# A change to a kernel

A Trainium2 kernel in raw Bass. Each change is traced through the code before it is run; then its result is given, and at the end why.

## The inputs

From the reference program:

~~~python
kernel_name = 'mk_lm_tower_d1_tok_ids1024_r4_e8c4a8'
~~~

The reference program's inputs, by name, type and shape:

~~~text
x: int32 [1, 2048]
L0_tok_weight: float32 [32000, 256]
L0_attn_w_cq: float32 [256, 96]
L0_attn_g_qnorm: float32 [96]
L0_attn_w_dq_nope: float32 [96, 512]
L0_attn_w_dq_rope: float32 [96, 1024]
L0_attn_w_ckv: float32 [256, 32]
L0_attn_g_kvnorm: float32 [32]
L0_attn_w_dk_nope: float32 [32, 512]
L0_attn_w_dv: float32 [32, 512]
L0_attn_w_krope: float32 [256, 64]
L0_attn_w_imp: float32 [256, 1]
L0_attn_w_selk: float32 [256, 1536]
L0_attn_w_selv: float32 [256, 512]
L0_attn_w_wink: float32 [256, 1536]
L0_attn_w_winv: float32 [256, 512]
L0_attn_w_gate: float32 [256, 3]
L0_attn_w_proj: float32 [512, 256]
L0_ffn_router_w: float32 [8, 256]
L0_ffn_w_gate: float32 [8, 512, 256]
L0_ffn_w_up: float32 [8, 512, 256]
L0_ffn_w_down: float32 [8, 256, 512]
~~~

## The kernel

This version passes the check below. Parts that the changes do not touch are left out, as marked.

~~~python
from contextlib import ExitStack
import concourse.bass as bass
from concourse import mybir
F32 = mybir.dt.float32
F32R = mybir.dt.float32r
BF16 = mybir.dt.bfloat16
I32 = mybir.dt.int32
ALU = mybir.AluOpType
ACT = mybir.ActivationFunctionType
AX = mybir.AxisListType
P = 128
T = 2048
C = 256
NT = T // P
KC = C // P
H = 16
NOPE, ROPE, HALF = 32, 64, 32
DQK = NOPE + ROPE
# ... lines 19 to 22 left out
SCALE = float(DQK) ** -0.5
MASKED = -1.0e30
CH = 512
NJ = T // CH
WINDOW, SELECT, LATENT = 0, 1, 2
NB = 3
GATE = {LATENT: 0, SELECT: 1, WINDOW: 2}
QA = DQK + NB
# ... lines 31 to 36 left out
NTL = (2 * T + E * (TOK - 1)) // TOK
# ... lines 38 to 41 left out
        self.eng, self.sem, self.base, self.n, self.after = eng, sem, base, 0, after
# ... lines 43 to 59 left out
def embed(nc, g, a, x, weight):
    ROWS = VOCAB // P
    NCHUNK, BUF = 16, 4
# ... lines 63 to 65 left out
    with ExitStack() as ctx:
# ... lines 67 to 69 left out
        part = tile("abs_part", [P, 2 * NCHUNK])
# ... lines 71 to 107 left out
        def _(pool):
            pool.dma_start(idx[:], x.rearrange("o (t p) -> p (o t)", p=P)).then_inc(s["idx"], 16)
            cst = Count(pool, s["const"])
            cst.add(nc.gpsimd.memset(g.ones[:], 1.0))
# ... lines 112 to 131 left out
            kw = wkw[:].rearrange("p k g n -> p g k n")
            nc.gpsimd.tensor_copy(wq_s[:, :, 0, :], wq[:]).then_inc(s["ws"], 1)
            nc.gpsimd.tensor_copy(wkw_s[:, :, 0], kw).then_inc(s["ws"], 1)
# ... lines 135 to 137 left out
            nc.gpsimd.tensor_tensor(wkw_s[:, :, 1], kw, wkw_s[:, :, 0].bitcast(F32), ALU.subtract).then_inc(s["ws"], 1)
        @block.scalar
        def _(act):
            for n in range(NCHUNK):
# ... lines 142 to 144 left out
                nc.scalar.activation(junk[:], wbuf[:, n % BUF, 0:SPLIT], ACT.Abs,
                                     accum_out=part[:, n:n + 1]).then_inc(s["act"], 1)
# ... lines 147 to 157 left out
        def _(pe):
            pe.wait_ge(s["const"], 1)
            pe.wait_ge(s["scale"], 1)
            nc.tensor.matmul(pt[:, 0:1], g.ones[:], tot[:], start=True, stop=True).then_inc(s["pe"], 1)
        @block.vector
        def _(dve):
            for n in range(NCHUNK):
                dve.wait_ge(ld[n % BUF], 16 * (n // BUF + 1))
                nc.vector.tensor_reduce(part[:, NCHUNK + n:NCHUNK + n + 1], wbuf[:, n % BUF, SPLIT:W], axis=AX.X,
# ... lines 167 to 170 left out
            nc.vector.tensor_reduce(tot[:], part[:], axis=AX.X, op=ALU.add).then_inc(s["scale"], 1)
# ... lines 172 to 188 left out
            nc.vector.tensor_tensor(g.U[:], rows[:], tsum[:].unsqueeze(2).to_broadcast([P, NT, C]),
# ... lines 190 to 201 left out
def project(nc, g, a):
    with ExitStack() as ctx:
        tile = lambda n, s, d=F32: ctx.enter_context(nc.sbuf_tensor(n, s, d))
        uT = tile("uT", [P, KC, T], F32R)
        lat_hi, lat_lo = tile("lat_hi", [P, T], F32R), tile("lat_lo", [P, T], F32R)
        cos, sin, cos_a, sin_a = (tile(n, [P, T]) for n in ("cos", "sin", "cos_a", "sin_a"))
# ... lines 208 to 217 left out
        srow = tile("score_row", [P, T])
        junk = tile("rank_junk", [P, T], BF16)
        before = tile("before", [P, P], BF16)
# ... lines 221 to 232 left out
        def _(sp):
# ... lines 234 to 240 left out
            sp.dma_start(cos_a[:], g.row_dram[0:1, :].to_broadcast([P, T])).then_inc(s["arld"], 16)
# ... lines 242 to 244 left out
            sp.dma_start(srow[:], g.row_dram[1:2, :].to_broadcast([P, T])).then_inc(s["row"], 16)
# ... lines 246 to 249 left out
            for j in range(NJ):
                for n, tab in enumerate((cos_a, sin_a)):
# ... lines 252 to 261 left out
            for j in range(NJ):
                sp.wait_ge(s["klo"], j + 1)
                for n, half in enumerate((kr_hi, kr_lo)):
                    sp.dma_start(g.kr_dram[n, :, j * CH:(j + 1) * CH], half[:, j % 2, :].bitcast(F32)).then_inc(s[f"kst{j % 2}"], 16)
            sp.wait_ge(s["llo"], NJ)
            for j in range(NJ):
                for n, half in enumerate((lat_hi, lat_lo)):
                    sp.dma_start(g.lat_dram[j, :, n * CH:(n + 1) * CH], half[0:QL, j * CH:(j + 1) * CH].bitcast(F32)).then_inc(s["ust"], 16)
            for n in range(NT // VG, 2 * NT // VG):
                store_values(n)
            for n in range(NG * NJ):
# ... lines 273 to 275 left out
                for i, half in enumerate((kn_hi, kn_lo)):
                    sp.dma_start(g.kn_dram[i, m * P:(m + 1) * P, j * CH:(j + 1) * CH], half[:, n % 3, :].bitcast(F32)).then_inc(s[f"nst{n % 3}"], 16)
# ... lines 278 to 284 left out
        def _(pool):
            pool.dma_start(cos[:], a["cos4"]).then_inc(s["tab"], 16)
            pool.dma_start(sin[:], a["sin4"]).then_inc(s["tab"], 16)
            pool.dma_start(gains[:, 0:QL], a["g_qnorm"].rearrange("(o n) -> o n", o=1).to_broadcast([P, QL])).then_inc(s["gain"], 16)
            pool.dma_start(gains[:, QL:P], a["g_kvnorm"].rearrange("(o n) -> o n", o=1).to_broadcast([P, KVL])).then_inc(s["gain"], 16)
# ... lines 290 to 313 left out
        def _(pe):
# ... lines 315 to 346 left out
            for t in range(NT):
                last = nc.tensor.matmul(bank[7][:, 0:3], g.ones[:], g.sm[:, t, GATE0:GATE0 + 3], start=(t == 0), stop=(t == NT - 1))
# ... lines 349 to 370 left out
            for t in range(NT):
                free_bank(NT + t)
                for n, (l, w) in enumerate(((lat_hi, wd_hi), (lat_hi, wd_lo), (lat_lo, wd_hi))):
                    last = nc.tensor.matmul(bank[t % 4][:], l[QL:P, t * P:(t + 1) * P], w[QL:P, 0, :], start=(n == 0), stop=(n == 2))
                last.then_inc(s["vps"], 1)
            for k in range(NG * NJ):
                m, j = divmod(k, NJ)
                free_bank(2 * NT + k)
                for n, (w, l) in enumerate(((wd_hi, lat_hi), (wd_hi, lat_lo), (wd_lo, lat_hi))):
# ... lines 380 to 382 left out
        def _(act):
            act.wait_ge(s["w"], 80)
            nc.scalar.copy(wsm_hi[:], wsm[:]).then_inc(s["whi"], 1)
            for n in range(0, 8, 2):
# ... lines 387 to 390 left out
                nc.scalar.copy(uT[:, kc, j * CH:(j + 1) * CH], bank[n % 4][:]).then_inc(s["ut"], 1)
# ... lines 392 to 395 left out
            nc.scalar.copy(wv_hi[:], wv[:]).then_inc(s["whi"], 1)
            nc.scalar.copy(wd_hi[QL:P], wd[QL:P]).then_inc(s["whi"], 1)
# ... lines 398 to 412 left out
            for j in range(NJ):
# ... lines 414 to 416 left out
                nc.scalar.copy(kr_hi[:, j % 2, :], full[:]).then_inc(s["khi"], 1)
            for j in range(NJ):
                act.wait_ge(s["lt"], j + 1)
                nc.scalar.copy(lat_hi[:, j * CH:(j + 1) * CH], bank[j % 2][:]).then_inc(s["lhi"], 1)
            for n in range(NT, 2 * NT):
                values(n)
            for k in range(NG * NJ):
# ... lines 424 to 426 left out
                nc.scalar.copy(vf[:, n % 3, :], bank[n % 4][:]).then_inc(s["vf"], 1)
                if k >= 3:
                    act.wait_ge(s[f"nst{k % 3}"], 32 * (k // 3))
                nc.scalar.copy(kn_hi[:, k % 3, :], bank[n % 4][:]).then_inc(s["vhi"], 1)
        @block.vector
        def _(dve):
# ... lines 433 to 459 left out
            v.add(nc.vector.tensor_tensor(lat[:, :, 0:QL], g.sm[:, :, 0:QL], ss[:, 0, :].unsqueeze(2).to_broadcast([P, NT, QL]), ALU.mult))
            v.add(nc.vector.tensor_tensor(lat[:, :, QL:P], g.sm[:, :, QL:P], ss[:, 1, :].unsqueeze(2).to_broadcast([P, NT, KVL]), ALU.mult))
            dve.wait_ge(s["gain"], 32)
            v.wait()
            nc.vector.tensor_tensor(lat[:], lat[:], gains[:].unsqueeze(1).to_broadcast([P, NT, P]), ALU.mult).then_inc(s["lat"], 1)
            dve.wait_ge(s["gt"], 1)
            v.add(nc.vector.tensor_scalar(g.gates[:], bank[7][:, 0:3], 1.0 / T, None, ALU.mult))
# ... lines 467 to 486 left out
            for t in range(NT):
# ... lines 488 to 490 left out
                v.add(nc.vector.tensor_scalar(junk[:, n:T], srow[:, n:T], sc, None, ALU.is_gt, ALU.add, accum_out=g.ranks[:, 0, t:t + 1]))
# ... lines 492 to 498 left out
def select(nc, g, a):
    with ExitStack() as ctx:
# ... lines 501 to 510 left out
        wk = tile("wselk", [P, KC, H * DQK])
        wv = tile("wselv", [P, KC, H * DV])
        ktm = tile("ks_tok", [KEEP, H, DQK])
        krt = tile("ks_rot", [KEEP, H, DQK])
# ... lines 515 to 517 left out
        khi = tile("ks_hi_all", [QA, H, P], F32R)
        klo = tile("ks_lo_all", [DQK, H, P], F32R)
# ... lines 520 to 522 left out
        s = {k: ctx.enter_context(nc.semaphore("s_" + k)) for k in
             ("w", "t", "p", "v", "flag", "run", "pos", "hot", "sel", "selc", "ks", "rope", "kt", "khi", "klo", "vsc", "vone", "st", "ge", "gx", "c1")}
        block = ctx.enter_context(nc.Block())
        @block.sync
        def _(sp):
# ... lines 528 to 533 left out
            sp.dma_start(g.ks_dram[:, 0:QA, :].rearrange("h r k -> r h k"), khi[:].bitcast(F32)).then_inc(s["st"], 16)
            sp.wait_ge(s["klo"], 4)
            sp.dma_start(g.ks_dram[:, QA:QA + DQK, :].rearrange("h r k -> r h k"), klo[:].bitcast(F32)).then_inc(s["st"], 16)
            sp.wait_ge(s["st"], 32)
        @block.gpsimd
        def _(pool):
# ... lines 540 to 551 left out
            c1.add(nc.gpsimd.memset(g.onehot[DQK:QA, :], 0.0))
            c1.wait()
            c1.add(nc.gpsimd.affine_select(out=g.onehot[DQK:QA, :], in_=g.onehot[DQK:QA, :], compare_op=ALU.not_equal, fill=1.0,
                                           base=0, pattern=[[-1, NB]], channel_multiplier=1))
            c1.wait()
            c1.add(nc.gpsimd.tensor_copy(khi[DQK:QA, :, :].rearrange("r h k -> r (h k)"),
                                         g.onehot[DQK:QA, SELECT:SELECT + 1].to_broadcast([NB, H * P])))
# ... lines 559 to 561 left out
        def _(pe):
# ... lines 563 to 566 left out
            nc.tensor.matmul(bank[0][:, 0:NT], g.ones[:], run[:], start=False, stop=True).then_inc(s["pos"], 1)
# ... lines 568 to 574 left out
            for n in range(4):
# ... lines 576 to 578 left out
                last.then_inc(s["ks"], 1)
            pe.wait_ge(s["rope"], 1)
            for h in range(H):
                last = nc.tensor.transpose(bank[h // 8][0:DQK, (h % 8) * KEEP:(h % 8 + 1) * KEEP], krt[:, h, :], g.ident[0:KEEP, 0:KEEP])
            last.then_inc(s["kt"], 1)
        @block.scalar
        def _(act):
            act.wait_ge(s["ge"], 1)
            nc.scalar.activation(gm[:, 2:5], g.gates[:], ACT.Exp, bias=gm[:, 0:1], accum_out=gm[:, 1:2]).then_inc(s["gx"], 1)
            act.wait_ge(s["ks"], 4)
            for r in range(0, P, KEEP):
                nc.scalar.copy(vs[r:r + KEEP], bank[6][0:KEEP, :].rearrange("p (h d) -> p h d", h=H)).then_inc(s["vsc"], 1)
            act.wait_ge(s["vsc"], 2)
            act.wait_ge(s["vone"], 1)
            nc.scalar.copy(g.v_one[:, :, DV:2 * DV], vs[:]).then_inc(s["vone"], 1)
            act.wait_ge(s["kt"], 1)
            act.wait_ge(s["c1"], 2)
            for n in range(2):
                for r in range(0, P, KEEP):
                    nc.scalar.copy(khi[0:DQK, 8 * n:8 * n + 8, r:r + KEEP], bank[n][0:DQK, :].rearrange("p (h k) -> p h k", h=8)).then_inc(s["khi"], 1)
        @block.vector
        def _(dve):
# ... lines 601 to 628 left out
            dve.wait_ge(s["ks"], 3)
# ... lines 630 to 633 left out
            x1, x2 = ktm[:, :, NOPE:NOPE + HALF], ktm[:, :, NOPE + HALF:DQK]
            cb = ck[:].unsqueeze(1).to_broadcast([KEEP, H, HALF])
            sbc = sk[:].unsqueeze(1).to_broadcast([KEEP, H, HALF])
# ... lines 637 to 640 left out
            v.add(nc.vector.tensor_copy(krt[:, :, 0:NOPE], ktm[:, :, 0:NOPE]))
            v.wait()
            v.add(nc.vector.tensor_tensor(krt[:, :, NOPE:NOPE + HALF], kt1[:], kt2[:], ALU.subtract))
            nc.vector.tensor_tensor(krt[:, :, NOPE + HALF:DQK], kt3[:], kt4[:], ALU.add).then_inc(s["rope"], 1)
            for n in range(2):
                dve.wait_ge(s["khi"], 2 * n + 2)
                for r in range(0, P, KEEP):
                    nc.vector.tensor_tensor(klo[:, 8 * n:8 * n + 8, r:r + KEEP], bank[n][0:DQK, :].rearrange("p (h k) -> p h k", h=8),
                                            khi[0:DQK, 8 * n:8 * n + 8, r:r + KEEP].bitcast(F32), ALU.subtract).then_inc(s["klo"], 1)
# ... lines 650 to 657 left out
def units():
    w = [row(WINDOW, j) for j in range(NJ)]
    w[1].insert(3, (SELECT, 0, 0))
    w[2].insert(6, (SELECT, 1, 0))
    w[3].insert(11, (SELECT, 3, 0))
    w[3].insert(5, (SELECT, 2, 0))
    return [u for r in w for u in r] + [u for j in range(NJ) for u in row(LATENT, j)]
UNITS = units()
NU = len(UNITS)
HU = UNITS.index((LATENT, 0, 0))
ORDER = (WINDOW, LATENT, SELECT)
LAST_UNIT = {b: max(i for i, u in enumerate(UNITS) if u[0] == b) for b in ORDER}
def outputs():
    first, last = {}, {}
    for i, (b, j, k) in enumerate(UNITS):
        first.setdefault((b, j), i)
        last[b, j] = i
    done = {o: n for n, o in enumerate(sorted(last, key=last.get))}
    late = sorted(last, key=last.get)[-2:]
    owner = {0: (late[0], -1), 1: (late[1], -1)}
    ends = lambda x: last[x[0]] + NU * x[1]
    bank, before = {}, {}
# ... lines 680 to 683 left out
        owner[n] = (o, 0)
    assert [owner[n][0] for n in (0, 1)] == late
    return done, {i: o for o, i in last.items()}, bank, before
DONE, ENDS, BANK, BEFORE = outputs()
PARTS = ("nope", "x1", "x2")
def max_tasks(h, b, js):
    if b == SELECT:
        return [("max", h, b, q, 0) for q in range(2)]
    return [("max", h, b, q, c) for j in js for q in range(4 * j, 4 * j + 4) for c in range(q // 4 + 1)]
def prep_tasks(g, j):
    return [("prep", g, what, j, part) for what in ("q", "kw") for part in range(3)]
def schedule():
    first = [t for j in range(NJ) for t in prep_tasks(0, j)] + max_tasks(0, SELECT, None) + max_tasks(0, WINDOW, range(NJ)) + [("neg", 0, 1)]
    at = {}
    def spread(h, tasks, lo, hi):
        for n, t in enumerate(tasks):
            at.setdefault((h, lo + n * (hi - lo) // len(tasks)), []).append(t)
    for h in range(H):
        if h + 4 < H:
            spread(h, prep_tasks(h // 4 + 1, h % 4), 1, 19)
# ... lines 704 to 710 stand in the diff
ALL_X = FIRST + [t for h in range(H) for i in range(NU) for t in AT.get((h, i), ())]
XN = {t: n for n, t in enumerate(ALL_X)}
NX = 3
PREP = [t for t in ALL_X if t[0] == "prep"]
OUTS = {t: n for n, t in enumerate(("out", g, what, j, r) for g in range(NG) for j in range(NJ) for what in ("q", "kw") for r in range(3))}
NO = 3
LAST_MAX = {(t[1], t[2]): XN[t] for t in ALL_X if t[0] == "max"}
XP = {t: n for n, t in enumerate(PREP)}
NEG = {t: n for n, t in enumerate(t for t in ALL_X if t[0] == "neg")}
PIN = [(g, j) for g in range(NG) for j in range(NJ)]
# ... lines 721 to 736 stand in the diff
        vals = {b: tile(n, [P, NT, P], F32R) for b, n in ((WINDOW, "v_win"), (LATENT, "v_lat"))}
        p_hi, p_lo = tile("p_hi", [P, SLOTS, CH], F32R), tile("p_lo", [P, LSLOTS, CH], F32R)
        prob = tile("prob", [P, NPROB, CH])
        raw_o = tile("raw_o", [P, 2, 3, CH])
        low_sum = tile("low_sum", [P, 2, 2, CH])
        weight = tile("o_weight", [P, 3, CH])
        sums, gates = tile("row_sums", [P, 3, NT]), tile("row_gates", [P, 3, NT])
        mpart = tile("max_part", [P, NT, NJ])
        nm = tile("neg_max", [P, 2 * NT])
        nm_t = tile("neg_max_t", [2 * NT, P], F32R)
        in_u, in_l = tile("in_u", [P, KC, CH], F32R), tile("in_lat", [QL, 2, CH], F32R)
        in_t = tile("in_tab", [P, 5, CH])
        wq, wkw = tile("in_wq", [QL, 2, 3 * P], F32R), tile("in_wkw", [P, 2, KC, 3 * P], F32R)
        turned = tile("turned", [P, 4, CH])
        full = tile("full", [P, NO, CH])
        st_hi, st_lo = tile("st_hi", [P, NO, CH], F32R), tile("st_lo", [P, NO, CH], F32R)
        ps_s = [ctx.enter_context(nc.psum_tensor(f"ps_s{i}", [P, CH], F32)) for i in range(3)]
        ps_o = [ctx.enter_context(nc.psum_tensor(f"ps_o{i}", [P, CH], F32)) for i in range(2)]
        ps_x = [ctx.enter_context(nc.psum_tensor(f"ps_x{i}", [P, CH], F32)) for i in range(NX)]
# ... lines 756 to 764 stand in the diff
        def back(h, i, lag):
            n = NU * h + i - lag
            return divmod(n, NU) if n >= 0 else None
        def width(i):
            b, j, k = UNITS[i]
            return (max(0, k - 4 * j) * P if b != SELECT else 0), (KEEP if b == SELECT else 0)
        def lower_count(h, i):
            own = LO_DVE if i in LO_DVE else LO_POOL
            return "lo_dve" if own is LO_DVE else "lo_pool", len(own) * h + own.index(i) + 1
        def lower_done(eng, h, i):
            if i < 0:
                h, i = h - 1, i + NU
            if h >= 0:
                name, n = lower_count(h, i)
                eng.wait_ge(s[name], n)
        def wait_unit(eng, name, h, i):
            if unit(h, i) > 0:
                eng.wait_ge(s[name], unit(h, i))
        def output_of(i):
# ... lines 784 to 786 left out
        def low_slot(b):
            return 0 if b == WINDOW else 1
        def low_stored(eng, b, h):
            if b == LATENT or h:
                prev = (SELECT, h) if b == LATENT else (WINDOW if b == WINDOW else LATENT, h - 1)
                low_count(eng, *prev)
                eng.wait_ge(s["o_read"], read_count(prev[0], NJ - 1, prev[1]))
        def low_count(eng, b, h):
            if b == WINDOW:
                eng.wait_ge(s["low0"], 32 * (h + 1))
            else:
                eng.wait_ge(s["low1"], 32 * (2 * h + (1 if b == SELECT else 2)))
        def row_start(part):
            return (0, NOPE, NOPE + HALF)[part]
        def out_number(t, part):
            return OUTS[("out", t[1], t[2], t[3], part)]
        def low_done(eng, n):
            m, k = divmod(n, 6)
            eng.wait_ge(s["low_pool" if k else "low_dve"], 5 * m + k if k else m + 1)
        def full_free(eng, n):
            n -= NO if n % 6 != 3 else 2 * NO
            if n >= 0:
                low_done(eng, n)
        @block.sync
        def _(sp):
            def load_ks(h):
                if h >= 2:
                    wait_unit(sp, "scores", h - 2, LAST_UNIT[SELECT])
                sp.dma_start(ks_hi[h % 2][:].bitcast(F32), g.ks_dram[h, 0:QA, :]).then_inc(s["ks"], 16)
                sp.dma_start(ks_lo[h % 2][:].bitcast(F32), g.ks_dram[h, QA:QA + DQK, :]).then_inc(s["ks"], 16)
            def load_q(h):
                if h >= 2:
                    wait_unit(sp, "scores", h - 2, NU - 1)
                for n, half in enumerate((q_hi, q_lo)):
# ... lines 821 to 834 stand in the diff
                for n, half in enumerate((k1_hi, k1_lo)):
                    sp.dma_start(half[0:NOPE, :].bitcast(F32), g.kn_dram[n, h * NOPE:(h + 1) * NOPE, :]).then_inc(s["k1"], 16)
            def load_v(h, b):
                if h >= 1:
                    wait_unit(sp, "pv", h - 1, LAST_UNIT[b])
                sp.dma_start(vals[b][:, :, DV:3 * DV].bitcast(F32), g.v_dram[0 if b == LATENT else 1, h].rearrange("p (t n) -> p t n", n=2 * DV)
                             ).then_inc(s["v_l" if b == LATENT else "v_w"], 16)
            def load_q_inputs(n):
                j = n % NJ
                if n:
                    sp.wait_ge(s["x_read"], XN[PREP[6 * n - 4]] + 1)
                sp.dma_start(in_l[:].rearrange("p s c -> p (s c)").bitcast(F32), g.lat_dram[j]).then_inc(s["in_q"], 16)
                sp.dma_start(in_t[:, 0, :], a["cos4"][:, j * CH:(j + 1) * CH]).then_inc(s["in_q"], 16)
                sp.dma_start(in_t[:, 1, :], a["sin4"][:, j * CH:(j + 1) * CH]).then_inc(s["in_q"], 16)
            def load_kw_inputs(n):
                j = n % NJ
                if n:
                    sp.wait_ge(s["x_read"], XN[PREP[6 * n - 1]] + 1)
                sp.dma_start(in_u[:].bitcast(F32), g.ut_dram[j]).then_inc(s["in_kw"], 16)
                sp.dma_start(in_t[:, 2:4, :].rearrange("p s c -> p (s c)"), g.tab_dram[j]).then_inc(s["in_kw"], 16)
                sp.dma_start(in_t[:, 4, :], g.row_dram[0:1, j * CH:(j + 1) * CH].to_broadcast([P, CH])).then_inc(s["in_kw"], 16)
# ... lines 856 to 860 left out
            def store_out(gr, j, what, part):
                n = OUTS[("out", gr, what, j, part)]
                sp.wait_ge(s["up"], n + 1)
                low_done(sp, n)
                dram = g.q_dram if what == "q" else g.kw_dram
                for i, half in enumerate((st_hi, st_lo)):
                    sp.dma_start(dram[i, gr, part, :, j * CH:(j + 1) * CH], half[:, n % NO, :].bitcast(F32)).then_inc(s[f"st{n % NO}"], 16)
# ... lines 868 to 871 left out
            def store_rows(h, n):
                sp.wait_ge(s["nmax_t"], NEG[("neg", h, n)] + 1)
                for r, b in enumerate((LATENT,) if n == 0 else (WINDOW, SELECT)):
                    sp.dma_start(q_hi[h % 2][DQK + b:DQK + b + 1, :].bitcast(F32).rearrange("o (t q) -> o t q", q=P),
                                 nm_t[r * NT:(r + 1) * NT, :].bitcast(F32)).then_inc(s["rows_l" if n == 0 else "rows_w"], 16)
# ... lines 877 to 881 left out
            def sums_stored(h):
                low_count(sp, WINDOW, h)
                low_count(sp, LATENT, h)
# ... lines 885 to 890 left out
            def load_weight(h):
# ... lines 892 to 895 left out
                for j in range(NJ):
                    sp.dma_start(weight[j * DV:(j + 1) * DV], src[j:j + 1].to_broadcast([DV, 3, CH])).then_inc(s["weight"], 16)
            def store_output(h):
                sp.wait_ge(s["done"], 2 * h + 2)
                sp.dma_start(g.o_dram[h], raw_o[:, h % 2, 0, :]).then_inc(s["store"], 16)
            load_weights(0)
            load_q_inputs(0)
            load_kw_inputs(0)
            load_ks(0)
            for n, half in enumerate((k1_hi, k1_lo)):
                sp.dma_start(half[NOPE:DQK, :].bitcast(F32), g.kr_dram[n]).then_inc(s["k1r"], 16)
            load_v(0, WINDOW)
            load_k1(0)
            for j in range(NJ):
                load_q_inputs(j + 1)
                for part in range(3):
                    store_out(0, j, "q", part)
                if j + 1 < NJ:
                    load_kw_inputs(j + 1)
                for part in range(3):
# ... lines 916 to 923 stand in the diff
            load_v(0, LATENT)
            load_ks(1)
            for h in range(H):
                gr, j = h // 4 + 1, h % 4
                prep = gr < NG
                n = NJ * gr + j + 1
                nxt = h + 1 < H
                same = nxt and (h + 1) % 4
                if h:
                    load_k1(h)
                    load_v(h, LATENT)
                if prep:
                    store_out(gr, j, "q", 0)
                if h:
# ... lines 938 to 944 stand in the diff
                    load_ks(h + 1)
                if prep:
                    if n < len(PIN):
                        load_q_inputs(n)
                    store_out(gr, j, "q", 1)
                    store_out(gr, j, "q", 2)
                if h:
                    store_inverse(h - 1)
                    load_weight(h - 1)
                if prep:
                    store_out(gr, j, "kw", 0)
                    if n < len(PIN):
                        load_kw_inputs(n)
                    store_out(gr, j, "kw", 1)
                    store_out(gr, j, "kw", 2)
                    if j == 3:
                        if gr + 1 < NG:
# ... lines 962 to 974 stand in the diff
                    store_rows(h + 1, 1)
            store_sums(H - 1, 1)
            load_sums(H - 1)
            store_inverse(H - 1)
            load_weight(H - 1)
            store_output(H - 1)
            sp.wait_ge(s["store"], 16 * H)
        def turn_sum(pool, t):
            if t[0] == "prep" and t[4] == 2:
                n = out_number(t, 1)
                pool.wait_ge(s["turn"], XP[t] // 3 + 1)
                for r, (x, y, op) in enumerate(((0, 2, ALU.subtract), (1, 3, ALU.add))):
                    full_free(pool, n + r)
                    nc.gpsimd.tensor_tensor(full[:, (n + r) % NO, :], turned[:, x, :], turned[:, y, :], op).then_inc(s["back"], 1)
        def turn_low(pool, t):
            if t[0] == "prep" and not (t[2] == "q" and t[4] == 0) and t[4] != 1:
                for part in ((0,) if t[4] == 0 else (1, 2)):
                    n = out_number(t, part)
                    pool.wait_ge(s["up"], n + 1)
                    nc.gpsimd.tensor_tensor(st_lo[:, n % NO, :], full[:, n % NO, :], st_hi[:, n % NO, :].bitcast(F32), ALU.subtract).then_inc(s["low_pool"], 1)
        def lower(eng, h, i):
            c, low = width(i)
            wait_unit(eng, "p_up", h, i)
            wait_unit(eng, "pv", h, i - LSLOTS)
            on_dve = i in LO_DVE
            ns = nc.vector if on_dve else nc.gpsimd
            upper = p_hi[low:P, i % SLOTS, c:CH]
            ns.tensor_tensor(upper if low else p_lo[:, i % LSLOTS, c:CH], prob[low:P, i % NPROB, c:CH],
                             upper.bitcast(F32), ALU.subtract).then_inc(s["lo_dve" if on_dve else "lo_pool"], 1)
        @block.gpsimd
        def _(pool):
            nc.gpsimd.memset(mpart[:], -3.0e38).then_inc(s["set"], 1)
            for b in (WINDOW, LATENT):
                for c in (0, 3 * DV):
                    nc.gpsimd.memset(vals[b][:, :, c:c + DV].bitcast(F32), 1.0).then_inc(s["set"], 1)
            for n, t in enumerate(FIRST):
# ... lines 1011 to 1013 left out
            for h in range(H):
                for i in range(NU):
                    for t in AT.get((h, i - 1), ()):
                        turn_sum(pool, t)
                    if i in LO_POOL:
                        lower(pool, h, i)
                    for t in AT.get((h, i - 3), ()):
                        turn_low(pool, t)
        def round_up(act, t):
            if t[0] != "prep" or t[4] == 1:
                return
            for part in ((0,) if t[4] == 0 else (1, 2)):
                n = out_number(t, part)
                if n >= NO:
                    act.wait_ge(s[f"st{n % NO}"], 32 * (n // NO))
                if t[2] == "q" and part == 0:
                    act.wait_ge(s["x"], XN[t] + 1)
                    src = ps_x[XN[t] % NX][:]
                elif part == 0:
                    act.wait_ge(s["full"], XP[t] // 6 + 1)
                    src = full[:, n % NO, :]
                else:
                    act.wait_ge(s["back"], 2 * (XP[t] // 3) + part)
                    src = full[:, n % NO, :]
# ... lines 1038 to 1045 stand in the diff
            def read_sums(h, i):
                out = output_of(i)
                if out:
                    b, j = out
                    wait_unit(act, "pv", h, i)
                    if j == 0:
                        low_stored(act, b, h)
                    nc.scalar.copy(low_sum[64 * (j % 2):64 * (j % 2) + 64, low_slot(b), j // 2, :], ps_o[BANK[out]][2 * DV:P, :]).then_inc(s["s_read"], 1)
            for h in range(H):
                for i in range(NU):
                    c, low = width(i)
                    wait_unit(act, "scores", h, i)
                    lower_done(act, h, i - NPROB)
                    nc.scalar.activation(prob[low:P, i % NPROB, c:CH], ps_s[i % 3][low:P, c:CH], ACT.Exp, scale=SCALE).then_inc(s["p_full"], 1)
                    wait_unit(act, "pv", h, i - SLOTS)
                    nc.scalar.activation(p_hi[:, i % SLOTS, c:CH], ps_s[i % 3][:, c:CH], ACT.Exp, scale=SCALE).then_inc(s["p_up"], 1)
                    for t in AT.get((h, i - 2), ()):
                        round_up(act, t)
                    if back(h, i, PV_LAG):
                        read_sums(*back(h, i, PV_LAG))
            for i in range(NU - PV_LAG, NU):
                read_sums(H - 1, i)
        def three(out, hi, lo, xhi, xlo, mid=None, rows=None):
            nc.tensor.matmul(out, hi, xhi, start=True, stop=False)
            if mid:
                mid()
            nc.tensor.matmul(out, hi[0:rows] if rows else hi, xlo, start=False, stop=False)
            return nc.tensor.matmul(out, lo, xhi[0:rows] if rows else xhi, start=False, stop=True)
        FIRST_MX = {}
        for t in ALL_X:
            if t[0] == "max":
                FIRST_MX.setdefault(t[1:3], t)
        def pe_task(pe, t):
            n = XN[t]
            bank = ps_x[n % NX]
            if n >= NX:
                pe.wait_ge(s["x_read"], n - NX + 1)
            if t[0] == "max":
                _, h, b, q, c = t
                par = h % 2
# ... lines 1086 to 1092 stand in the diff
                    for r in range(8):
                        last = nc.tensor.matmul(bank[:, r * KEEP:(r + 1) * KEEP], q_hi[par][0:DQK, (8 * q + r) * P:(8 * q + r + 1) * P],
                                                ks_hi[par][0:DQK, 0:KEEP], start=True, stop=True)
                else:
                    w = min(CH, (q + 1) * P - c * CH)
                    diag = c == q // 4
                    last = nc.tensor.matmul(bank[:, 0:w], q_hi[par][0:DQK, q * P:(q + 1) * P], k_hi[b][par][0:DQK, c * CH:c * CH + w],
                                            start=True, stop=not diag)
                    if diag:
                        last = nc.tensor.matmul(bank[:, w - P:w], g.ident16[:], g.mask_qk[:], start=False, stop=True)
            elif t[0] == "prep":
                _, gr, what, j, part = t
                m = NJ * gr + j
                cols = slice(part * P, (part + 1) * P)
                if part == 0:
                    pe.wait_ge(s["in_" + what], 48 * (m + 1))
                    pe.wait_ge(s["w"], 32 * (gr + 1))
                if what == "q":
                    last = three(bank[:], wq[:, 0, cols], wq[:, 1, cols], in_l[:, 0, :], in_l[:, 1, :])
                else:
                    for kc in range(KC):
                        for w in range(2):
                            last = nc.tensor.matmul(bank[:], wkw[:, w, kc, cols], in_u[:, kc, :],
                                                    start=(kc == 0 and w == 0), stop=(kc == KC - 1 and w == 1))
            else:
                _, h, which = t
                pe.wait_ge(s["nmax"], NEG[t] + 1)
                rows = NT * (1 + which)
                last = nc.tensor.transpose(bank[0:rows, 0:P], nm[:, 0:rows], g.ident[:])
            last.then_inc(s["x"], 1)
        def pe_scores(pe, h, i):
            b, j, k = UNITS[i]
# ... lines 1125 to 1131 stand in the diff
            diag = b != SELECT and k >= 4 * j
            wait_unit(pe, "p_up", h, i - 3)
            qs, ks = slice(j * CH + col, (j + 1) * CH), slice(k * P, (k + 1) * P)
            bank = ps_s[i % 3]
            mid = (lambda: nc.tensor.matmul(bank[:, col:col + P], g.ident16[:], g.mask_kq[:], start=False, stop=False)) if diag else None
            aug = DQK + b + 1
            three(bank[:, col:CH], k_hi[b][par][0:aug, ks], k_lo[b][par][:, ks], q_hi[par][0:aug, qs], q_lo[par][:, qs], mid, DQK).then_inc(s["scores"], 1)
        def pe_values(pe, h, i):
            b, j, k = UNITS[i]
            if j == 0 and k == 0 and b != SELECT:
                pe.wait_ge(s["v_w" if b == WINDOW else "v_l"], 16 * (h + 1))
            lower_done(pe, h, i)
            out, back_h = BEFORE[b, j]
            if k == 0 and h + back_h >= 0:
                pe.wait_ge(s["o_read"], read_count(*out, h + back_h))
                pe.wait_ge(s["s_read"], read_count(*out, h + back_h))
            bank = ps_o[BANK[b, j]]
            c, low = width(i)
            w = vals[b][:, k, :] if b != SELECT else g.v_one[:, h, :]
            last = nc.tensor.matmul(bank[:, c:CH], w, p_hi[:, i % SLOTS, c:CH], start=(k == 0), stop=bool(low))
            if not low:
                last = nc.tensor.matmul(bank[:, c:CH], w, p_lo[:, i % LSLOTS, c:CH], start=False, stop=output_of(i) is not None)
            last.then_inc(s["pv"], 1)
        @block.tensor
        def _(pe):
# ... lines 1157 to 1163 stand in the diff
                    tasks = AT.get((h, i), ())
                    for n, t in enumerate(tasks or [None]):
                        if t:
                            pe_task(pe, t)
                        if n == 0 and back(h, i, PV_LAG):
                            pe_values(pe, *back(h, i, PV_LAG))
            for i in range(NU - PV_LAG, NU):
                pe_values(pe, H - 1, i)
        def dve_task(dve, t):
            n = XN[t]
            bank = ps_x[n % NX]
            if t[0] == "max":
                _, h, b, q, c = t
                dve.wait_ge(s["x"], n + 1)
                if b == SELECT:
                    ins = nc.vector.tensor_reduce(nm[:, NT + 8 * q:NT + 8 * q + 8],
                                                  bank[:].rearrange("p (q k) -> p q k", k=KEEP), axis=AX.X, op=ALU.max, negate=True)
                else:
                    w = min(CH, (q + 1) * P - c * CH)
                    ins = nc.vector.tensor_reduce(mpart[:, q, c:c + 1], bank[:, 0:w], axis=AX.X, op=ALU.max)
                ins.then_inc(s["x_read"], 1)
                if n == LAST_MAX[h, b] and b != SELECT:
                    dve.wait_ge(s["x_read"], n + 1)
                    nc.vector.tensor_reduce(nm[:, 0:NT], mpart[:], axis=AX.X, op=ALU.max, negate=True).then_inc(s["nmax"], 1)
            elif t[0] == "neg":
                _, h, which = t
                dve.wait_ge(s["x"], n + 1)
                if which == 0:
                    dve.wait_ge(s["rows_w"], 32 * (h + 1))
                elif h:
                    dve.wait_ge(s["rows_l"], 16 * h)
# ... lines 1195 to 1198 left out
            else:
                _, gr, what, j, part = t
                m = NJ * gr + j
                dve.wait_ge(s["x"], n + 1)
                if part == 0:
                    dve.wait_ge(s["in_" + what], 48 * (m + 1))
                tab = in_t
                if part == 0:
# ... lines 1207 to 1217 left out
                else:
# ... lines 1219 to 1221 left out
                    if part == 1:
# ... lines 1223 to 1243 left out
        def dve_finish(dve, h, step):
            if step == 0:
                dve.wait_ge(s["gset"], NB)
# ... lines 1247 to 1265 left out
        def _(dve):
            for b in range(NB):
                r = ORDER.index(b)
                nc.vector.tensor_copy(gates[:, r, :], g.gates[:, GATE[b]:GATE[b] + 1].to_broadcast([P, NT])).then_inc(s["gset"], 1)
# ... lines 1270 to 1272 left out
            for h in range(H):
                for i in range(NU):
# ... lines 1275 to 1278 left out
                    if back(h, i, PV_LAG):
                        dve_output(dve, *back(h, i, PV_LAG))
                    if h and i in FINISH:
                        dve_finish(dve, h - 1, FINISH[i])
                if NU - 1 in LO_DVE:
                    lower(dve, h, NU - 1)
            for i in range(NU - PV_LAG, NU):
# ... lines 1286 to 1288 left out
def mix(nc, g, a):
    with ExitStack() as ctx:
# ... lines 1291 to 1305 left out
        x_hi, x_lo = tile("x2T_hi", [P, KC, T], F32R), tile("x2T_lo", [P, KC, T], F32R)
# ... lines 1307 to 1335 left out
        def _(sp):
# ... lines 1337 to 1346 left out
            sp.dma_start(g.x2_dram[T:T + P, :], zrow[:]).then_inc(s["x2st"], 16)
            for acc in g.acc_dram:
                sp.dma_start(acc[T:T + P, :], zrow[:]).then_inc(s["h1st"], 16)
            for j in range(NJ):
                sp.dma_start(g.acc_dram[1][j * CH:(j + 1) * CH, :].rearrange("(t p) c -> p t c", p=P),
                             zrow[:].unsqueeze(1).to_broadcast([P, CH // P, C])).then_inc(s["h1st"], 16)
# ... lines 1353 to 1361 left out
        def _(pool):
# ... lines 1363 to 1374 left out
            ramp(dummy[:], [[0, 1]], T + 1, 1)
# ... lines 1376 to 1384 left out
        def _(pe):
            def out_product(t):
# ... lines 1387 to 1391 left out
                for k in range(KB):
                    for i, (l, w) in enumerate(((o_hi, wp_hi), (o_hi, wp_lo), (o_lo, wp_hi))):
# ... lines 1394 to 1407 left out
            def logits(j):
                pe.wait_ge(s["xlo"], KC * (j + 1))
                for t in range(4 * j, 4 * j + 4):
                    for kc in range(KC):
                        for n, (l, w) in enumerate(((x_hi, rw_hi), (x_hi, rw_lo), (x_lo, rw_hi))):
# ... lines 1413 to 1430 left out
            nc.tensor.matmul(bank[1][:, 0:E * NT], g.ones[:], flat(excl), start=False, stop=True)
            nc.tensor.matmul(bank[2][:, 0:E], g.ones[:], incl[:, :, NT - 1], start=True, stop=True).then_inc(s["rank"], 1)
# ... lines 1433 to 1439 left out
        def _(act):
            act.wait_ge(s["w"], 16)
            act.wait_ge(s["rw"], 32)
            nc.scalar.copy(wp_hi[:], wp[:]).then_inc(s["whi"], 1)
            nc.scalar.copy(rw_hi[:], rw[:]).then_inc(s["whi"], 1)
            def upper_outputs(n):
# ... lines 1446 to 1448 left out
                nc.scalar.copy(o_hi[:, n % 2], o[:, n % 2]).then_inc(s["ohi"], 1)
# ... lines 1450 to 1452 left out
            def upper_x(j):
                for kc in range(KC):
                    n = KC * j + kc
                    act.wait_ge(s["xt"], n + 1)
                    nc.scalar.copy(x_hi[:, kc, j * CH:(j + 1) * CH], bank[4 + n % 4][:]).then_inc(s["xhi"], 1)
# ... lines 1458 to 1472 left out
        def _(dve):
# ... lines 1474 to 1534 left out
            wide = lambda t: t.unsqueeze(2).to_broadcast([P, NT, E])
            def gate(scores, m, best, weight, n, banned):
                step(nc.vector.tensor_reduce(m, scores, axis=AX.X, op=ALU.max))
                step(nc.vector.tensor_tensor(sc["tie"][:], scores, wide(m), ALU.is_equal))
# ... lines 1539 to 1573 left out
            step(nc.vector.tensor_tensor(cmp[:], cnt[:].unsqueeze(2).to_broadcast([P, E, E]), full256[:].unsqueeze(1).to_broadcast([P, E, E]), ALU.is_gt))
            step(nc.vector.tensor_reduce(ntile[:], cmp[:], axis=AX.X, op=ALU.add))
            step(nc.vector.tensor_tensor_scan(cum[:], ntile[:], zero8[:], 0.0, ALU.add, ALU.add))
            step(nc.vector.tensor_tensor(teq[:], itile[:].unsqueeze(2).to_broadcast([P, NTL, E]), cum[:].unsqueeze(1).to_broadcast([P, NTL, E]), ALU.is_ge))
# ... lines 1578 to 1581 left out
            step(nc.vector.tensor_tensor(slotpos[:], bank[1][:, 0:E * NT].rearrange("p (e t) -> p e t", e=E),
                                         base[:].unsqueeze(2).to_broadcast([P, E, NT]), ALU.add))
# ... lines 1584 to 1587 left out
            step(nc.vector.tensor_tensor(ge[:], slot[:].unsqueeze(2).to_broadcast([P, N2, NCOL + 1]),
                                         bound[:].unsqueeze(1).to_broadcast([P, N2, NCOL + 1]), ALU.is_ge))
# ... lines 1590 to 1593 left out
            cols = lambda t, n: t.unsqueeze(2).to_broadcast([P, n, NCOL])
# ... lines 1595 to 1600 left out
            for q in range(4):
                n = slice(8 * q, 8 * q + 8)
                nc.vector.tensor_tensor(ohb[:, n, :], iota_b[:].unsqueeze(1).to_broadcast([P, 8, P]),
                                        sb[:, n].unsqueeze(2).to_broadcast([P, 8, P]), ALU.is_equal).then_inc(s["ohb"], 1)
# ... lines 1605 to 1611 left out
def experts(nc, g, a, out):
    with ExitStack() as ctx:
# ... lines 1614 to 1684 left out
        def _(pe):
# ... lines 1686 to 1693 left out
            def gate_up(i):
# ... lines 1695 to 1698 left out
                for f in range(FB):
                    n = FB * i + f
                    cols = slice(f * P, (f + 1) * P)
                    for ps, m, sem, free in ((ps_g, 0, "g", "silu"), (ps_u, 2, "u", "hm")):
                        if n >= 2:
                            pe.wait_ge(s[free], n - 1)
                        for kc in range(KC):
                            for k, (w, x) in enumerate(((hi, xhi), (hi, xlo), (lo, xhi))):
# ... lines 1707 to 1709 left out
            def down(i):
# ... lines 1711 to 1713 left out
                for q in range(HT):
                    if i:
                        pe.wait_ge(s["yw"], HT * (i - 1) + q + 1)
                    for f in range(FB):
                        wcols = slice((f % 2) * C, (f % 2 + 1) * C)
                        for k, (h, w) in enumerate(((h_hi, hi), (h_hi, lo), (h_lo, hi))):
# ... lines 1720 to 1731 left out
        def _(act):
            def upper_gate(i, f):
# ... lines 1734 to 1736 left out
                nc.scalar.copy(wt[i % 2][0][:, f, :], raw[i % 2][:, f, :]).then_inc(s["whi"], 1)
            def upper_down(i):
                if i >= 2:
                    act.wait_ge(s["y"], HT * (i - 1))
                nc.scalar.copy(wt[i % 2][0][:, 4:6, :], raw[i % 2][:, 4:6, :]).then_inc(s["whi"], 1)
            def upper_x(i):
# ... lines 1743 to 1745 left out
                nc.scalar.copy(xt[i % 2][0][:].rearrange("p k t -> p (k t)"), ps_t[:]).then_inc(s["xhi"], 1)
            def upper_h(i, f):
# ... lines 1748 to 1751 left out
                nc.scalar.copy(h_hi[:, i % 2, f, :], hm[:, n % 2, :]).then_inc(s["hi"], 1)
# ... lines 1753 to 1816 left out
def layer(nc, a, out):
    g = Tiles()
    scratch = lambda n, *s: nc.dram_tensor(n + "_scratch", list(s), F32).ap()
    g.h0_dram, g.row_dram = scratch("h0", P, NT * C), scratch("row", 2, T)
    g.wq_dram, g.wkw_dram = scratch("wq", NG, QL, 2 * 3 * P), scratch("wkw", NG, P, 2 * KC * 3 * P)
    g.ut_dram, g.lat_dram, g.tab_dram = scratch("ut", NJ, P, KC, CH), scratch("lat", NJ, QL, 2 * CH), scratch("tab", NJ, P, 2 * CH)
    g.q_dram, g.kw_dram = scratch("q", 2, NG, 3, P, T), scratch("kw", 2, NG, 3, P, T)
    g.kn_dram, g.kr_dram = scratch("kn", 2, H * NOPE, T), scratch("kr", 2, ROPE, T)
    g.v_dram, g.ks_dram = scratch("v", 2, H, P, NT * 2 * DV), scratch("ks", H, QA + DQK, P)
    g.sums_dram, g.inv_dram = scratch("sums", 2, 3, T), scratch("inv", 2, 3, T)
    g.x2_dram = scratch("x2", T + P, C)
    g.acc_dram = [scratch(f"acc{q}", T + P, C) for q in range(TOK // P)]
    g.o_dram = scratch("o", H, P, CH)
    with ExitStack() as ctx:
        tile = lambda n, s, d=F32: ctx.enter_context(nc.sbuf_tensor(n, s, d))
        g.ident, g.ones = tile("ident", [P, P]), tile("ones", [P, P])
        g.ident16, g.mask_qk, g.mask_kq = tile("ident16", [P, P], BF16), tile("mask_qk", [P, P], BF16), tile("mask_kq", [P, P], BF16)
        g.gates, g.onehot = tile("gates", [P, 3]), tile("onehot", [QA, NB])
# ... lines 1835 to 1860 left out
_OUTS = [((1, T, C), "float32")]
def rope_tables():
    import numpy as np
    f = (np.float32(1.0) / np.power(np.float32(10000.0), np.arange(0, ROPE, 2, dtype=np.float32) / np.float32(ROPE))).astype(np.float32)
    angle = np.outer(np.arange(T, dtype=np.float32), f).astype(np.float32)
    c, s = np.cos(angle), np.sin(angle)
    return {"cos4": np.tile(c.T, (4, 1)), "sin4": np.tile(s.T, (4, 1)), "cos_tok": c[:KEEP].copy(), "sin_tok": s[:KEEP].copy()}
def head_layout(q_nope, q_rope, k_window):
# ... lines 1869 to 1872 left out
    kw = rows(k_window)
    return {"wq_all": flat(parts(rows(q_nope), rows(q_rope))), "wkw_all": flat(parts(kw[..., 0:NOPE], kw[..., NOPE:DQK]))}
# ... lines 1875 to 1879 left out
def kernel(**inputs):
# ... lines 1881 to 1892 left out
    outs = [nc.dram_tensor(f"out_{i}_dram", shape, _mybir.dt.from_np(_np.dtype(dtype)), kind="ExternalOutput").ap()
            for i, (shape, dtype) in enumerate(_OUTS)]
# ... lines 1895 to 1898 left out
~~~

## The check

Each version is built for the chip and then run in the instruction-level simulator with its race detector on. The run must end, and the outputs must be finite and agree with the reference within bounds. A version can fail by a data race, a semaphore race, a deadlock, NaN or inf, wrong values, a read of memory that it has not written, or a refusal by the build. The simulator fills memory that was never written with NaN and refuses most reads of bytes that still belong to an earlier tile.

## Change 1, to the kernel above

~~~diff
--- before.py
+++ after.py
@@ -704,7 +704,7 @@
         spread(h, max_tasks(h, LATENT, range(NJ)), 9, HU - 5)
         spread(h, [("neg", h, 0)], HU - 5, HU - 4)
         if h + 1 < H:
-            spread(h, max_tasks(h + 1, SELECT, None) + max_tasks(h + 1, WINDOW, range(NJ)), HU - 4, NU - 7)
+            spread(h, max_tasks(h + 1, SELECT, None) + max_tasks(h + 1, WINDOW, range(NJ)), HU + 4, NU - 7)
             spread(h, [("neg", h + 1, 1)], NU - 7, NU - 6)
     return first, at
 FIRST, AT = schedule()
@@ -721,16 +721,15 @@
 CAUSAL = [i for i in range(NU) if UNITS[i][0] != SELECT]
 LO_DVE = sorted(CAUSAL[2::4] + [i for i in range(NU) if UNITS[i][0] == SELECT])
 LO_POOL = [i for i in range(NU) if i not in LO_DVE]
-PV_LAG = 4
-SLOTS, LSLOTS = 6, 4
+PV_LAG = 5
+SLOTS, LSLOTS = 7, 6
 NPROB = 3
 def attend(nc, g, a):
     with ExitStack() as ctx:
         tile = lambda n, s, d=F32: ctx.enter_context(nc.sbuf_tensor(n, s, d))
         q_hi = [tile(f"q_hi{i}", [QA, T], F32R) for i in range(2)]
         q_lo = [tile(f"q_lo{i}", [DQK, T], F32R) for i in range(2)]
-        kw_hi = [tile(f"kw_hi{i}", [QA, T], F32R) for i in range(2)]
-        kw_lo = tile("kw_lo", [DQK, T], F32R)
+        kw_hi, kw_lo = tile("kw_hi", [QA, T], F32R), tile("kw_lo", [DQK, T], F32R)
         k1_hi, k1_lo = tile("k1_hi", [QA, T], F32R), tile("k1_lo", [DQK, T], F32R)
         ks_hi = [tile(f"ks_hi{i}", [QA, P], F32R) for i in range(2)]
         ks_lo = [tile(f"ks_lo{i}", [DQK, P], F32R) for i in range(2)]
@@ -756,9 +755,9 @@
         s = {k: ctx.enter_context(nc.semaphore("h_" + k)) for k in
              ("scores", "p_full", "p_up", "lo_pool", "lo_dve", "pv", "x", "x_read", "turn", "back", "full", "up", "low_dve", "low_pool", "nmax", "nmax_t",
               "o_read", "s_read", "low0", "low1", "sums", "inv", "inv_st", "weight", "norm", "done", "store", "set", "ones", "gset", "k1r",
-              "ks", "q", "kw", "kw_low", "k1", "v_w", "v_l", "rows_w", "rows_l", "in_q", "in_kw", "w", "st0", "st1", "st2")}
+              "ks", "q", "kw", "k1", "v_w", "v_l", "rows_w", "rows_l", "in_q", "in_kw", "w", "st0", "st1", "st2")}
         block = ctx.enter_context(nc.Block())
-        k_hi = {LATENT: [k1_hi] * 2, WINDOW: kw_hi, SELECT: ks_hi}
+        k_hi = {LATENT: [k1_hi] * 2, WINDOW: [kw_hi] * 2, SELECT: ks_hi}
         k_lo = {LATENT: [k1_lo] * 2, WINDOW: [kw_lo] * 2, SELECT: ks_lo}
         def unit(h, i):
             return NU * h + i + 1
@@ -821,14 +820,13 @@
                     for part in range(3):
                         sp.dma_start(half[h % 2][row_start(part):row_start(part) + NOPE, :].bitcast(F32),
                                      g.q_dram[n, h // 4, part, h % 4 * NOPE:(h % 4 + 1) * NOPE, :]).then_inc(s["q"], 16)
-            def load_kw(h, n):
-                back_h = (2, 1)[n]
-                if h >= back_h:
-                    wait_unit(sp, "scores", h - back_h, LAST_UNIT[WINDOW])
-                half = (kw_hi[h % 2], kw_lo)[n]
-                for part in range(3):
-                    sp.dma_start(half[row_start(part):row_start(part) + NOPE, :].bitcast(F32),
-                                 g.kw_dram[n, h // 4, part, h % 4 * NOPE:(h % 4 + 1) * NOPE, :]).then_inc(s[("kw", "kw_low")[n]], 16)
+            def load_kw(h):
+                if h >= 1:
+                    wait_unit(sp, "scores", h - 1, LAST_UNIT[WINDOW])
+                for n, half in enumerate((kw_hi, kw_lo)):
+                    for part in range(3):
+                        sp.dma_start(half[row_start(part):row_start(part) + NOPE, :].bitcast(F32),
+                                     g.kw_dram[n, h // 4, part, h % 4 * NOPE:(h % 4 + 1) * NOPE, :]).then_inc(s["kw"], 16)
             def load_k1(h):
                 if h >= 1:
                     wait_unit(sp, "scores", h - 1, LAST_UNIT[LATENT])
@@ -916,8 +914,7 @@
                     store_out(0, j, "kw", part)
             outputs_stored(0)
             load_q(0)
-            load_kw(0, 0)
-            load_kw(0, 1)
+            load_kw(0)
             load_weights(1)
             load_kw_inputs(NJ)
             store_rows(0, 1)
@@ -938,7 +935,6 @@
                     store_sums(h - 1, 1)
                 if same:
                     load_q(h + 1)
-                    load_kw(h + 1, 0)
                 if h:
                     load_sums(h - 1)
                 if h and nxt:
@@ -962,13 +958,12 @@
                             load_weights(gr + 1)
                         outputs_stored(gr)
                         load_q(h + 1)
-                        load_kw(h + 1, 0)
                 if h:
                     store_output(h - 1)
                 store_rows(h, 0)
                 store_sums(h, 2)
                 if nxt:
-                    load_kw(h + 1, 1)
+                    load_kw(h + 1)
                     load_v(h + 1, WINDOW)
                 store_sums(h, 0)
                 if nxt:
@@ -1038,8 +1033,7 @@
                 nc.scalar.copy(st_hi[:, n % NO, :], src).then_inc(s["up"], 1)
         @block.scalar
         def _(act):
-            for half in kw_hi:
-                nc.scalar.copy(half[DQK:QA, :], g.onehot[DQK:QA, WINDOW:WINDOW + 1].to_broadcast([NB, T])).then_inc(s["ones"], 1)
+            nc.scalar.copy(kw_hi[DQK:QA, :], g.onehot[DQK:QA, WINDOW:WINDOW + 1].to_broadcast([NB, T])).then_inc(s["ones"], 1)
             nc.scalar.copy(k1_hi[DQK:QA, :], g.onehot[DQK:QA, LATENT:LATENT + 1].to_broadcast([NB, T])).then_inc(s["ones"], 1)
             for t in FIRST:
                 round_up(act, t)
@@ -1086,7 +1080,7 @@
                 if t == FIRST_MX[h, b]:
                     pe.wait_ge(s["q"], 96 * (h + 1))
                     name = {SELECT: "ks", WINDOW: "kw", LATENT: "k1"}[b]
-                    pe.wait_ge(s[name], (48 if b == WINDOW else 32) * (h + 1))
+                    pe.wait_ge(s[name], (96 if b == WINDOW else 32) * (h + 1))
                     if b == LATENT:
                         pe.wait_ge(s["k1r"], 32)
                 if b == SELECT:
@@ -1125,7 +1119,6 @@
             par = h % 2
             if i == 0:
                 pe.wait_ge(s["rows_w"], 32 * (h + 1))
-                pe.wait_ge(s["kw_low"], 48 * (h + 1))
             if i == HU:
                 pe.wait_ge(s["rows_l"], 16 * (h + 1))
             col, _ = width(i)
@@ -1157,7 +1150,7 @@
             for t in FIRST:
                 pe_task(pe, t)
             pe.wait_ge(s["set"], 5)
-            pe.wait_ge(s["ones"], 3)
+            pe.wait_ge(s["ones"], 2)
             for h in range(H):
                 for i in range(NU):
                     pe_scores(pe, h, i)
~~~

### Trace

**Step 1. The hunks, in order.**
- `schedule()`: the SELECT and WINDOW max tasks of head h+1 start at `HU + 4` instead of `HU - 4`. The end stays at `NU - 7`.
- Constants: `PV_LAG` 4→5, `SLOTS` 6→7 (`p_hi`), `LSLOTS` 4→6 (`p_lo`). `kw_hi` goes from two tiles to one.
- Semaphores: `kw_low` goes, and `k_hi[WINDOW]` is `[kw_hi] * 2`.
- `load_kw(h)` loads both halves, six DMAs on `kw`, after scores of head h-1.
- Prologue: one `load_kw(0)`.
- Both early `load_kw(h + 1, 0)` calls go. `load_kw(h + 1)` stands after `store_sums(h, 2)`.
- ACT fills `kw_hi[DQK:QA]` once, so `ones` totals 2.
- PE: the `kw` wait becomes 96 per head, the `kw_low` wait at i == 0 goes, and `ones` is awaited at 2.

**Step 2. Unit numbers.** `row` is left out. The causal shapes (`diag ... k >= 4 * j`, `start=(k == 0)`, max tasks up to `q // 4`) point to 4j+4 units per row: 4+8+12+16 = 40 per branch. With four SELECT units, HU = 44 and NU = 84. The SELECT units lie at 4+3 = 7, 13+6 = 19, 26+5 = 31 and 26+12 = 38. LAST_UNIT[SELECT] = 38 and LAST_UNIT[WINDOW] = 43.

**Step 3. Do the rings survive the head boundary?** Slots are indexed by `i % SLOTS` with i restarting at 0 each head, while waits use the running count. 84 % 7 = 0, 84 % 6 = 0 and 84 % 3 = 0. Unit (h,0) takes slot 0, and its predecessor by seven is (h-1,77), with 77 % 7 = 0. For `p_lo`, 78 % 6 = 0. The waits name the right owners.

**Step 4. Overwriting p_hi and p_lo.** ACT writes `p_hi` for i after `wait_unit(act, "pv", h, i - SLOTS)`. At i = 7 that is pv ≥ 1, so unit 0 was consumed. PE reached that matmul only past `lower_done(pe, h, i)`, so the DVE or Pool read of the slot is done too. `lower` waits pv(i-6) before writing `p_lo[i % 6]`. The same holds at (h,3): it needs (h-1,81), and 81 % 6 = 3.

**Step 5. Can the longer lag make a cycle?** PE in iteration i issues scores(i), the first task, then values(i-5). ACT at i needs scores(i) and pv(i-7), which was issued in iteration i-2. `lower(i)` needs p_up(i) and pv(i-6), issued in i-1. Apart from the row waits at i == 0 and i == HU, PE scores(i) needs only p_up(i-3). ACT `read_sums` at i needs pv(i-5), after scores(i) on PE. If the bank's previous output had ended as late as u-1, PE values(u) in iteration u+5 would wait for ACT's read in iteration u+4, and scores(u+4) is already issued. Every edge points to earlier work. The tails, `range(NU - PV_LAG, NU)`, run 79..83, which are the five units left over.

**Step 6. Task order.** There are 42 tasks over 48..77: position 48 + n·29//42. n = 0 and 1 (SELECT) fall at 48, n = 2 (first WINDOW) at 49, n = 41 at 76, and neg(h+1,1) at 77. LATENT maxes end by 38 and neg(h,0) is at 39, so `ALL_X` keeps its order and so do bank numbers, `NEG` and `LAST_MAX`. Two adjacent iterations hold at most three tasks. A second task at i therefore waits, through `x_read` n-2, for a task no later than i-2. The DVE lines that place its tasks are left out. The same three-bank rule already serves the doubled-up LATENT tasks.

**Step 7. Is the later kw load a deadlock?** PE at (h,49) waits for kw ≥ 96(h+2). Does SP get there without PE passing 49? Ahead of `load_kw(h + 1)` stand `store_output(h - 1)`, `store_rows(h, 0)` and `store_sums(h, 2)`. `FINISH` is left out, which raises the question whether `done` comes late. PE itself waits at i == HU, unit 44, for `rows_l` ≥ 16(h+1), and that DMA is issued after `store_output(h - 1)`. So that output must already be complete before unit 44 for the old code to run at all, and PE's scores reach 49 only after 44. `FINISH` itself is untouched. `store_sums(h, 2)` names SELECT through `ORDER`. Its last values run in PE iteration 43 and ACT reads them in its iteration 43. The load then needs scores (h,43). Nothing in this chain needs PE at 49.

**Step 8. The other cycle: sums of h-1 under lag 5.** (h-1,83) is consumed in PE iteration (h,4), and ACT and DVE read it there. `load_v(h, LATENT)` waits for it, then `store_sums(h - 1, 1)` follows. SELECT j = 0 ends at 7 and ACT reads it at 12, waiting for low1 ≥ 64h. SP needs only the prep task at 1, rounded at 3, and iteration 4. No loop. For LATENT j = 0, read at 47+5 = 52, low1 ≥ 32(2h+1) comes from `store_sums(h, 2)`, ahead of the kw load. DVE calls `dve_output` before `dve_finish` in an iteration. The exact `FINISH` indices cannot be tested against the one-iteration shift.

**Step 9. Overwriting single kw_hi.** Readers for head h are its WINDOW maxes, issued in head h-1, and scores up to unit 43. `load_kw(h + 1)` waits for scores (h,43). The Trainium skill's "TensorE: Matmul & The Clock Gate" page says that MATMULs start and complete in program order, so this count covers the maxes as well. First reads of head h+1 are at (h,49), behind the 96(h+2) wait. No head-h WINDOW score comes after 43, so none reads new keys. `kw_lo` has the same readers less the maxes.

**Step 10. The kw count.** Six DMAs of 16 make 96. Could batches h and h+1 mix? Batch h+1 is issued after scores (h,43), which PE issued after meeting 96(h+1). Batch h was complete, so the DMA page's warning about two transfers filling one count does not bite. Removing the `kw_low` wait leaves no hole: the 96 wait at the first WINDOW max covers `kw_lo` before (h+1,0). For head 0, `FIRST` contains that max.

**Step 11. DRAM source.** For a new group, `outputs_stored(gr)` runs at j == 3, before `load_kw(h + 1)` on SP. For h = 0, `outputs_stored(0)` precedes `load_kw(0)`.

**Step 12. Ones rows.** Increments are `kw_hi` and `k1_hi`: 2, matching `pe.wait_ge(s["ones"], 2)`. The DMAs write partitions 0..95 and ACT writes 96..98, so they are disjoint and never reloaded. Maxes read `0:DQK` only, and scores come after the wait.

**Step 13. Space.** `p_hi` grows 2048 bytes, `p_lo` grows 4096 and the removed tile frees 8192 per partition. The total falls by 2048.

**Step 14. Finding.** The riskiest new access is the six-DMA overwrite of `kw_hi` and `kw_lo` for h+1. `wait_unit(sp, "scores", h - 1, LAST_UNIT[WINDOW])` closes it, and the move to `HU + 4` keeps PE's new wait behind unit 43. The remainder is hidden `FINISH` and DVE ordering. The forecast is a pass.

Verdict before the run: it passes the check (chance of passing: 90 in 100).

### Result

The version passed the check. It also gave the right result on a Trainium2 chip.

## Why change 1 passed

A near version failed with a data race:

~~~text
RaceCondition: Single-core race (core 0)
WRITE(p_hi) without proper synchronization with prior op READ(p_hi) which is PE instruction #1143, but this WRITE is only synchronized with PE instructions through #1127.
Prior Instruction I-14962 :  PE Matmult wait:S[h_lo_pool]>=58 out=[dt.float32@ps_o1_set:[[512, 128], [1, 512]]] in=[dt.float32r@p_hi_set:[[4096, 128], [1, 512]], dt.float32r@v_lat_set+1152:[[2048, 128], [1, 128]]] start_tensor_calc=False stop_tensor_calc=False tile_size=(128, 128) tile_position=(0, 0) 
[cut]
~~~

From that version to this one:

~~~diff
--- before.py
+++ after.py
@@ -722,6 +722,6 @@
 LO_DVE = sorted(CAUSAL[2::4] + [i for i in range(NU) if UNITS[i][0] == SELECT])
 LO_POOL = [i for i in range(NU) if i not in LO_DVE]
-PV_LAG = 6
-SLOTS, LSLOTS = 8, 6
+PV_LAG = 5
+SLOTS, LSLOTS = 7, 6
 NPROB = 3
 def attend(nc, g, a):
~~~

The easiest place to break is the `p_hi` ring. ACT writes slot `i % SLOTS`, with `i` restarting at 0 in every head, but it waits by running count: `wait_unit(act, "pv", h, i - SLOTS)`. The two name the same slot across a head boundary only if NU is a multiple of SLOTS. This rule comes from the code.

NU is 84, and the message agrees with that count: `h_lo_pool>=58` is head 0, unit 80 under `LO_POOL`, and its `p_hi` operand starts at slot 0.

The near version had `SLOTS, LSLOTS = 8, 6`, and 84 % 8 = 4. Unit (1,0) then writes slot 0 after waiting for pv of (0,76), whose slot is 4. The last reader of slot 0 is (0,80), which nothing in that wait covers. The message reports exactly a WRITE of `p_hi` against that READ. It does not name the writing unit; (1,0) is likely.

`SLOTS, LSLOTS = 7, 6` keeps it right. 84 % 7 = 0, so (h,0) waits for (h-1,77), the previous owner of slot 0. `p_lo` is also aligned, as 84 % 6 = 0, and its LSLOTS is 6 in both versions. PV_LAG differs too, but the wrong owner follows from SLOTS alone; lag 5 with eight slots is not run.

The trace in hindsight. The forecast was right. Step 3 decided it: it tested 84 against 7, 6 and 3 at the head boundary, the relation the near version broke. Step 4 carried it to the waits. The final step ranked the `kw_hi` overwrite as riskiest, though the near run points at the `p_hi` ring.

Step 6 says "Two adjacent iterations hold at most three tasks." That is true of the moved tasks in 48..77, but over the whole schedule iterations 9 and 10 hold four while h + 4 < H: three LATENT maxes and one prep. The other recounted numbers stand.

The unit count in step 2 rested on the left-out `row`; the message's 58 supports it. Steps 6, 7 and 8 left DVE placement and `FINISH` open. The pass settles that no deadlock arose there in the simulator, and the chip run gave the right result.

To carry over. When a ring's depth changes and its slot is a per-head index modulo the depth while its wait uses a running count, check that the units per head divide evenly by the new depth, and name the slot's true last reader at the head boundary.
